# A change to a kernel

A Trainium2 kernel in raw Bass. Each change is traced through the code before it is run; then its result is given, and at the end why.

## The inputs

The reference program's inputs, by name, type and shape:

~~~text
L0_attn_x: float32 [4, 1024, 128]
L0_attn_W_Q: float32 [512, 128]
L0_attn_W_K: float32 [512, 128]
L0_attn_W_V: float32 [512, 128]
L0_attn_W_g_w: float32 [512, 128]
L0_attn_W_g_b: float32 [512]
L0_attn_W_O: float32 [128, 512]
L0_attn_decay_log: float32 [8]
L0_ffn_router_w: float32 [8, 128]
L0_ffn_w1: float32 [8, 256, 128]
L0_ffn_w2: float32 [8, 128, 256]
L1_attn_norm_w: float32 [128]
L1_attn_Win: float32 [128, 256]
L1_attn_b_in: float32 [256]
L1_attn_conv_w: float32 [256, 1, 4]
L1_attn_conv_b: float32 [256]
L1_attn_A: float32 [256, 16, 16]
L1_attn_Bm: float32 [256, 16, 1]
L1_attn_Cm: float32 [256, 1, 16]
L1_attn_Wout: float32 [256, 128]
L1_attn_b_out: float32 [128]
L1_ffn_router_w: float32 [128, 8]
L1_ffn_w1: float32 [8, 128, 512]
L1_ffn_b1: float32 [8, 512]
L1_ffn_w2: float32 [8, 512, 128]
L1_ffn_b2: float32 [8, 128]
L1_ffn_sw1: float32 [128, 512]
L1_ffn_sb1: float32 [512]
L1_ffn_sw2: float32 [512, 128]
L1_ffn_sb2: float32 [128]
~~~

## The kernel

This version passes the check below. Parts that the changes do not touch are left out, as marked.

~~~python
from contextlib import ExitStack
import numpy as np
import concourse.bass as bass
from concourse import mybir
F32 = mybir.dt.float32
U32 = mybir.dt.uint32
ALU = mybir.AluOpType
ACT = mybir.ActivationFunctionType
AX = mybir.AxisListType
P = 128
BATCH, SEQ, D = 4, 1024, 128
CHUNKS = SEQ // P
WIDE = BATCH * P
HEADS, DK = 8, 64
# ... lines 15 to 19 left out
def at(i, per_turn, k):
    return i * per_turn + k
def wide(ap, n=BATCH):
    return ap.rearrange("p (b f) -> p b f", b=n)
class Scope:
    def __init__(self, nc, ctx, name):
        self.nc, self.ctx, self.name = nc, ctx, name
    def sb(self, name, cols, parts=P):
        return self.ctx.enter_context(self.nc.sbuf_tensor(f"{self.name}_{name}", [parts, cols], F32))
    def bank(self, name):
        return self.ctx.enter_context(self.nc.psum_tensor(f"{self.name}_{name}", [P, 512], F32))
    def sem(self, name):
        return self.ctx.enter_context(self.nc.semaphore(f"{self.name}_{name}"))
TILES = BATCH * CHUNKS
# ... lines 34 to 42 left out
class Front:
    def __init__(self, S, ident, of, turns=2):
        self.ident, self.of = ident, of
        self.xn = [S.sb(f"xn{k}", WIDE) for k in range(turns)]
        self.turn = [S.bank(f"turn{k}") for k in range(turns)]
        self.filled, self.moments, self.rstd_ready, self.held = (
            S.sem(n) for n in "filled moments rstd_ready held".split())
# ... lines 50 to 61 left out
    def moments_of(self, dve, n=0, tiles=slice(0, TILES)):
        mean, var, vpe, apart = (t[:, tiles] for t in (self.of.mean, self.of.var, self.of.vpe, self.of.apart))
        by_tile = self.of.stats[:, :].rearrange("p (t s) -> p t s", s=6)
# ... lines 65 to 81 left out
    def transpose(self, pe, i, k):
        pe.wait_ge(self.normal, i + 1)
        for b in range(BATCH):
            mm = pe.transpose(self.turn[k][:, b * P:(b + 1) * P], self.xn[k][:, b * P:(b + 1) * P], self.ident[:, :])
        mm.then_inc(self.turned, 1)
def attention_phase(nc, xs, of, x, wq, wk, wv, wg, bg, wo, decay_all, decay_pair, ident_d, lag_d, causal_d, tpos_d, left_d,
                    queue, results):
    with ExitStack() as ctx:
        S = Scope(nc, ctx, "attn")
        ident, lag, causal, tpos = S.sb("ident", P), S.sb("lag", P), S.sb("causal", P), S.sb("tpos", P)
# ... lines 92 to 113 left out
        front = Front(S, ident, of, 1)
        turn, stp = front.turn[0], S.bank("stp")
# ... lines 116 to 131 left out
        def target(i, p):
# ... lines 133 to 214 left out
        def _(pool):
# ... lines 216 to 219 left out
            pool.memset(empty[:, :].rearrange("p (r f) -> p r f", f=ROW)[:, :, 0:D], 0.0).then_inc(s["zeroed"], 1)
# ... lines 221 to 243 left out
        def _(pe):
# ... lines 245 to 273 left out
            def scores(i, p, first):
# ... lines 275 to 277 left out
                for b in range(BATCH):
                    cols = slice(p * WIDE + b * P, p * WIDE + (b + 1) * P)
                    for h in range(2):
                        rows = slice(h * DK, (h + 1) * DK)
# ... lines 282 to 284 left out
            def carried(i, p, first):
# ... lines 286 to 289 left out
                for b in range(BATCH):
                    cols = slice(p * WIDE + b * P, p * WIDE + (b + 1) * P)
                    for h in range(2):
                        rows = slice(h * DK, (h + 1) * DK)
# ... lines 294 to 318 left out
            def combined(i):
                pe.wait_ge(s["yT"], at(i, 4, PAIRS + 1))
                for b in range(BATCH):
                    for p in range(PAIRS):
                        cols = slice(p * WIDE + b * P, p * WIDE + (b + 1) * P)
# ... lines 324 to 374 left out
        def _(dve):
            dve.memset(v1[:, :], 1.0)
            dve.memset(state[:, :], 0.0).then_inc(s["state"], PAIRS)
            dve.wait_ge(s["first_in"], 16)
# ... lines 379 to 392 left out
            dve.tensor_tensor(m3, m3, causal[:, :].unsqueeze(1).to_broadcast([P, HEADS, P]), ALU.mult).then_inc(s["gmul"], 1)
            dve.sem_inc(s["res"], 1)
            dve.sem_inc(s["yT"], 1)
# ... lines 396 to 404 left out
            def masked(i, p):
                dve.wait_ge(s["score"], at(i, 4, p + 1))
                dve.tensor_tensor(a[:, :].rearrange("p (h b t) -> p h b t", h=2, b=BATCH),
                                  score[:, :].rearrange("p (h b t) -> p h b t", h=2, b=BATCH),
                                  mask[:, 2 * p * P:(2 * p + 2) * P].rearrange("p (h t) -> p h t", h=2).unsqueeze(2)
                                  .to_broadcast([P, 2, BATCH, P]), ALU.mult).then_inc(s["a"], 1)
# ... lines 411 to 415 left out
            def divided(i, p, between):
# ... lines 417 to 419 left out
                dve.tensor_scalar(d3, o[:, :, :, DK], DEN_EPS, 2.0, ALU.add, ALU.mult).then_inc(s["den"], 1)
# ... lines 421 to 425 left out
                dve.tensor_tensor(y[p % 2][:, :].rearrange("p (b h j) -> p h b j", b=BATCH, h=2), o[:, :, :, 0:DK],
                                  r3.unsqueeze(3).to_broadcast([P, 2, BATCH, DK]), ALU.mult).then_inc(s["y"], 1)
            def added(i):
                dve.wait_ge(s["out"], at(i, 1, 1))
                xc = xs[:, bass.ds(i * WIDE, WIDE)]
                dve.tensor_tensor(xc, stp[:, :], xc, ALU.add).then_inc(s["res"], 1)
                dve.wait_ge(s["res"], at(i, 1, 2))
                dve.sem_inc(front.held, 1)
                of.of_chunk(dve, xs, i)
            def step(i, p, first=False, last=False):
# ... lines 436 to 439 left out
                if p == 0 and not last:
# ... lines 441 to 443 left out
                    dve.sem_inc(front.held, 1)
# ... lines 445 to 469 left out
EXPERTS = 8
HID0, HID1 = 256, 512
CAPACITY = int(np.ceil(2 * 1.25 * BATCH * SEQ / EXPERTS))
# ... lines 473 to 481 left out
def mixture_phase(nc, xs, of, name, hidden, act_fn, router, w1, w2, ident_d, rank_d, coming):
    with ExitStack() as ctx:
        S = Scope(nc, ctx, name)
        nexp = EXPERTS
        HB = hidden // P
        ident, rank = S.sb("ident", P), S.sb("rank", EXPERTS * TILES)
        R = S.sb("router", EXPERTS)
        W1, W2 = S.sb("W1", nexp * hidden), S.sb("W2", nexp * HB * P)
        XT = S.sb("XT", CHUNKS * WIDE)
        NE = EXPERTS * TILES
        logits, eq, rest = S.sb("logits", NE), S.sb("eq", NE), S.sb("rest", NE)
        masks, gates = S.sb("masks", 2 * NE), S.sb("gates", NE)
        best, second, w_a, w_b = (S.sb(n, TILES) for n in ("best", "second", "w_a", "w_b"))
        hT = [S.sb(f"hT{k}", HB * WIDE) for k in range(2)]
        xc = [S.sb(f"xc{k}", WIDE) for k in range(2)]
        gcol = S.sb("gcol", BATCH * nexp)
        front = Front(S, ident, of)
        hid = [S.bank(f"hid{k}") for k in range(3)]
        outp = [S.bank(f"outp{k}") for k in range(2)]
        s = {n: S.sem(n) for n in "loaded columns whole lg_mm lg_out chain expd recip gcol hid act outp acc".split()}
        loads = [(ident, ident_d), (rank, rank_d), (R, router)]
        late = [(W1, w1), (W2, w2)]
        late_in, coming_in = S.sem("late_in"), S.sem("coming_in")
        by_tile = lambda t: t.rearrange("p (e n) -> p e n", e=EXPERTS)
# ... lines 506 to 509 left out
        def _(sp):
            for dst, src in loads:
                sp.dma_start(dst[:, :], src).then_inc(s["loaded"], 16)
            for dst, src in late:
                sp.dma_start(dst[:, :], src).then_inc(late_in, 16)
            for dst, src in coming:
                sp.dma_start(dst[:, :], src).then_inc(coming_in, 16)
            sp.wait_ge(coming_in, 16 * len(coming))
# ... lines 518 to 521 left out
        def _(pe):
# ... lines 523 to 543 left out
            pe.wait_ge(late_in, 16 * len(late))
            with pe.Fori(0, CHUNKS) as i:
                def hidden_of(e):
                    for m in range(HB):
                        k = e * HB + m
                        pe.wait_ge(s["act"], at(i, nexp * HB, k + 1))
                        pe.matmul(hid[k % 3][:, :], W1[:, (e * HB + m) * P:(e * HB + m + 1) * P],
                                  XT[:, bass.ds(i * WIDE, WIDE)], start=True, stop=True).then_inc(s["hid"], 1)
                def output_of(e):
                    pe.wait_ge(s["act"], at(i, nexp * HB, 3 + (e + 1) * HB))
                    pe.wait_ge(s["acc"], at(i, nexp, e + 1))
                    for b in range(BATCH):
                        for m in range(HB):
                            mm = pe.matmul(outp[e % 2][:, b * P:(b + 1) * P],
                                           hT[e % 2][:, m * WIDE + b * P:m * WIDE + (b + 1) * P],
                                           W2[:, (e * HB + m) * P:(e * HB + m + 1) * P],
                                           start=(m == 0), stop=(m == HB - 1))
                    mm.then_inc(s["outp"], 1)
# ... lines 562 to 567 left out
        def _(act):
            act.sem_inc(s["lg_mm"], 2)
            act.sem_inc(s["act"], 3)
            with act.Fori(0, CHUNKS // 2) as i:
                for k in range(2):
                    act.wait_ge(front.turned, at(i, 2, k + 1))
# ... lines 574 to 576 left out
                    act.activation(xc[k][:, :], front.turn[k][:, :], ACT.Copy).then_inc(s["columns"], 1)
            act.wait_ge(s["expd"], 1)
            act.activation(w_b[:, :], w_b[:, :], ACT.Exp).then_inc(s["recip"], 1)
            with act.Fori(0, CHUNKS) as i:
                for e in range(nexp):
                    for m in range(HB):
                        k = e * HB + m
                        act.wait_ge(s["hid"], at(i, nexp * HB, k + 1))
# ... lines 585 to 589 left out
        def _(dve):
            count = [0]
            def chain(ins):
                count[0] += 1
                ins.then_inc(s["chain"], 1)
                dve.wait_ge(s["chain"], count[0])
            dve.sem_inc(s["lg_out"], 2)
            dve.sem_inc(s["acc"], 2)
# ... lines 598 to 602 left out
            def logits_kept(i, k):
                dve.wait_ge(s["lg_mm"], at(i, 2, k + 3))
                dve.tensor_copy(by_chunk(logits[:, :])[:, :, :, bass.ds(i * 2 + k, 1)],
                                wide(outp[k][:, :])[:, :, 0:EXPERTS].unsqueeze(3)).then_inc(s["lg_out"], 1)
            with dve.Fori(0, CHUNKS // 2 - 1) as i:
                for k in range(2):
                    dve.wait_ge(front.turned, at(i, 2, k + 1))
# ... lines 610 to 625 left out
            dve.tensor_tensor(w_b[:, :], second[:, :], best[:, :], ALU.subtract).then_inc(s["expd"], 1)
# ... lines 627 to 633 left out
            with dve.Fori(0, CHUNKS) as i:
                dve.wait_ge(s["acc"], at(i, nexp, 2))
                dve.tensor_copy(g3[:, :, 0:EXPERTS].unsqueeze(3), by_chunk(gates[:, :])[:, :, :, bass.ds(i, 1)]
                                ).then_inc(s["gcol"], 1)
                dve.wait_ge(s["gcol"], at(i, 1, 1))
                for e in range(nexp):
                    dve.wait_ge(s["outp"], at(i, nexp, e + 1))
                    dve.wait_ge(s["acc"], at(i, nexp, e + 2))
                    for b in range(BATCH):
                        xb = xs[:, bass.ds(i * WIDE + b * P, P)]
                        last = dve.scalar_tensor_tensor(xb, outp[e % 2][:, b * P:(b + 1) * P],
                                                        gcol[:, b * nexp + e:b * nexp + e + 1], xb, ALU.mult, ALU.add)
                    last.then_inc(s["acc"], 1)
                dve.wait_ge(s["acc"], at(i, nexp, nexp + 2))
                dve.sem_inc(front.held, 1)
                of.of_chunk(dve, xs, i)
GROUP = 2 * P
SLOT_TURNS = CAPACITY // GROUP
SLOTS = EXPERTS * CAPACITY
ROW = D + 1
# ... lines 654 to 659 stand in the diff
        S = Scope(nc, ctx, "routed")
        HB = HID1 // P
        NE = EXPERTS * TILES
        ident, rank, R = S.sb("ident", P), S.sb("rank", NE), S.sb("router", EXPERTS)
        before, restart = S.sb("before", P), S.sb("restart", 2 * NE)
        place = S.sb("place", NE)
        left, tpos = S.sb("left", 1), S.sb("tpos", P)
        lane, steps = S.sb("lane", 1), S.sb("steps", CAPACITY // P)
        position = S.sb("position", CAPACITY // P)
        second_choice = S.sb("second_choice", SLOTS // P)
        taken = S.sb("taken", EXPERTS)
        SW1, SW2, SB1, SB2 = S.sb("SW1", HID1), S.sb("SW2", HB * P), S.sb("SB1", HB), S.sb("SB2", P)
        W1, W2, B1, B2 = (S.sb("W1", EXPERTS * HID1), S.sb("W2", EXPERTS * HB * P), S.sb("B1", EXPERTS * HB),
                          S.sb("B2", EXPERTS * P))
        XN, XT = S.sb("XN", TILES * ROW), S.sb("XT", CHUNKS * WIDE)
        shared = S.sb("shared", CHUNKS * WIDE)
        logits, eq, rest = S.sb("logits", NE), S.sb("eq", NE), S.sb("rest", NE)
        masks, incl, pos = S.sb("masks", 2 * NE), S.sb("incl", 2 * NE), S.sb("pos", 2 * NE)
        ones = S.sb("ones", P)
# ... lines 679 to 700 stand in the diff
        late = [(W1, w1), (W2, w2), (B1, b1), (B2, b2)]
        by_tile = lambda t: t.rearrange("p (e n) -> p e n", e=EXPERTS)
        by_chunk = lambda t: t.rearrange("p (e b c) -> p b e c", e=EXPERTS, b=BATCH)
        by_row = lambda t: t.rearrange("p (n f) -> p n f", f=ROW)
# ... lines 705 to 714 stand in the diff
                sp.dma_start(dst[:, :], src).then_inc(s["loaded"], 16)
            for dst, src in shared_loads:
# ... lines 717 to 736 stand in the diff
        def _(pool):
            front.inverse_deviation(pool)
            with pool.Fori(0, CHUNKS // 2) as i:
                for k in range(2):
                    pool.wait_ge(front.normal, at(i, 2, k + 1))
                    pool.sem_inc(front.held, 1)
                    pool.tensor_copy(by_row(XN[:, bass.ds(i * 2 * BATCH * ROW + k * BATCH * ROW, BATCH * ROW)])[:, :, 0:D],
# ... lines 744 to 772 stand in the diff
            def logits_of(i, k):
                pe.wait_ge(s["columns"], at(i, 2, k + 1))
                pe.wait_ge(s["lg_out"], at(i, 2, k + 1))
                again = P // EXPERTS
                for b in range(BATCH):
                    mm = pe.matmul(outp[k][:, b * P:(b + 1) * P].rearrange("p (r e) -> p r e", r=again),
                                   xc[k][:, b * P:(b + 1) * P],
                                   R[:, :].unsqueeze(1).to_broadcast([P, again, EXPERTS]), start=True, stop=True)
                mm.then_inc(s["lg_mm"], 1)
            front.transpose(pe, 0, 0)
            with pe.Fori(0, CHUNKS // 2 - 1) as i:
                front.transpose(pe, i * 2 + 1, 1)
# ... lines 785 to 790 left out
            def shared_hidden(c):
                for m in range(HB):
                    if c:
                        pe.wait_ge(s["s_act"], (c - 1) * HB + m + 1)
                    pe.matmul(banks[m][:, :], SW1[:, m * P:(m + 1) * P], XT[:, c * WIDE:(c + 1) * WIDE],
                              start=True, stop=True).then_inc(s["s_hid"], 1)
            def shared_output(c):
                pe.wait_ge(s["s_act"], (c + 1) * HB)
                if c >= 2:
                    pe.wait_ge(s["s_evac"], c - 1)
                for b in range(BATCH):
                    for m in range(HB):
                        mm = pe.matmul(outp[c % 2][:, b * P:(b + 1) * P],
                                       hT[c % 2][:, m * WIDE + b * P:m * WIDE + (b + 1) * P],
                                       SW2[:, m * P:(m + 1) * P], start=(m == 0), stop=(m == HB - 1))
                mm.then_inc(s["s_outp"], 1)
            pe.wait_ge(s["shared_in"], 16 * len(shared_loads))
            pe.wait_ge(s["columns"], CHUNKS)
            pe.wait_ge(s["lg_out"], CHUNKS + 2)
            shared_hidden(0)
            shared_output(0)
# ... lines 812 to 866 stand in the diff
            with act.Fori(0, CHUNKS // 2) as i:
                for k in range(2):
                    act.wait_ge(front.turned, at(i, 2, k + 1))
                    act.activation(XT[:, bass.ds(i * 2 * WIDE + k * WIDE, WIDE)], front.turn[k][:, :], ACT.Copy)
                    act.wait_ge(s["lg_mm"], at(i, 2, k + 1))
                    act.activation(xc[k][:, :], front.turn[k][:, :], ACT.Copy).then_inc(s["columns"], 1)
            act.wait_ge(s["expd"], 1)
            act.activation(logits[:, :], logits[:, :], ACT.Exp).then_inc(s["exped"], 1)
            def shared_gate(c):
                for m in range(HB):
                    act.wait_ge(s["s_hid"], c * HB + m + 1)
                    act.activation(hT[c % 2][:, m * WIDE:(m + 1) * WIDE], banks[m][:, :], ACT.Silu,
                                   bias=SB1[:, m:m + 1]).then_inc(s["s_act"], 1)
            def shared_kept(c):
                act.wait_ge(s["s_outp"], c + 1)
                act.activation(shared[:, c * WIDE:(c + 1) * WIDE], outp[c % 2][:, :], ACT.Copy).then_inc(s["s_evac"], 1)
            act.wait_ge(s["shared_in"], 16 * len(shared_loads))
            shared_gate(0)
            shared_kept(0)
            shared_gate(1)
            for c in range(1, CHUNKS):
                if c + 1 < CHUNKS:
# ... lines 889 to 910 stand in the diff
                last.then_inc(s["scaled"], 1)
        @block.vector
        def _(dve):
            count = [0]
            def chain(ins):
                count[0] += 1
                ins.then_inc(s["chain"], 1)
                dve.wait_ge(s["chain"], count[0])
            dve.sem_inc(s["lg_out"], 2)
            chain(dve.memset(ones[:, :], 1.0))
            front.moments_of(dve)
            dve.wait_ge(front.rstd_ready, 1)
# ... lines 923 to 926 left out
            chain(dve.tensor_scalar(lane[:, :], left[:, :], -1.0, float(P - 1), ALU.mult, ALU.add))
            chain(dve.tensor_scalar(steps[:, :], tpos[:, 0:CAPACITY // P], -1.0, float(P), ALU.add, ALU.mult))
# ... lines 929 to 933 left out
            def logits_kept(i, k):
                dve.wait_ge(s["lg_mm"], at(i, 2, k + 3))
                dve.tensor_copy(by_chunk(logits[:, :])[:, :, :, bass.ds(i * 2 + k, 1)],
                                wide(outp[k][:, :])[:, :, 0:EXPERTS].unsqueeze(3)).then_inc(s["lg_out"], 1)
            with dve.Fori(0, CHUNKS // 2 - 1) as i:
                for k in range(2):
                    dve.wait_ge(front.turned, at(i, 2, k + 1))
# ... lines 941 to 952 left out
            dve.tensor_tensor(L, L, spread(best), ALU.subtract).then_inc(s["expd"], 1)
# ... lines 954 to 961 left out
            dve.sem_inc(s["masked"], 1)
            dve.wait_ge(s["prefix"], 1)
            within, totals = front.turn[0], front.turn[1]
            chain(dve.tensor_tensor_scan(incl[:, :], restart[:, :], totals[:, :], 0.0, ALU.mult, ALU.add))
            chain(dve.tensor_tensor(pos[:, :], incl[:, :], totals[:, :], ALU.subtract))
            chain(dve.tensor_tensor(pos[:, :], pos[:, :], within[:, :], ALU.add))
            chain(dve.tensor_scalar(taken[:, :], incl[:, TILES - 1:NE:TILES], float(CAPACITY), None, ALU.min))
            P2 = by_tile(pos[:, NE:])
            chain(dve.tensor_tensor(P2, P2, taken[:, :].unsqueeze(2).to_broadcast([P, EXPERTS, TILES]), ALU.add))
            chain(dve.scalar_tensor_tensor(masks[:, :], pos[:, :], float(CAPACITY), masks[:, :], ALU.is_lt, ALU.mult))
            both = lambda t: t.rearrange("p (c n) -> p c n", c=2)
            chain(dve.tensor_tensor(both(pos[:, :]), both(pos[:, :]),
                                    place[:, :].unsqueeze(1).to_broadcast([P, 2, NE]), ALU.add))
            chain(dve.tensor_tensor(pos[:, :], pos[:, :], masks[:, :], ALU.mult))
            for choice in range(2):
                chain(dve.tensor_reduce(slot_f[:, choice * TILES:(choice + 1) * TILES],
# ... lines 978 to 983 stand in the diff
                                    taken[:, :].unsqueeze(2).to_broadcast([P, EXPERTS, turns]), ALU.is_ge))
            chain(dve.tensor_scalar(second_choice[:, :], second_choice[:, :], float(BATCH * SEQ), None, ALU.mult))
            chain(dve.tensor_tensor(RS, L, M1, ALU.mult))
            chain(dve.tensor_reduce(w_a[:, :], experts_inside(RS), AX.X, ALU.add))
            chain(dve.tensor_tensor(RS, L, M2, ALU.mult))
            chain(dve.tensor_reduce(w_b[:, :], experts_inside(RS), AX.X, ALU.add))
            chain(dve.tensor_tensor(best[:, :], w_a[:, :], w_b[:, :], ALU.add))
            chain(dve.tensor_scalar(best[:, :], best[:, :], float(np.finfo(np.float32).eps), None, ALU.max))
# ... lines 992 to 1046 stand in the diff
GROUPS = D_IN // GC
HALVES = D_IN // P
SUPER = 2
REACH = SUPER * POS
SUPERS = SEQ // REACH
COLS = BATCH * SUPERS
LEVELS = 5
SCANS = 5
assert 2 ** LEVELS == REACH and 2 ** SCANS == SUPERS
AHEAD = 4
RMS_EPS = 1e-6
TRIO = 3
TRIOS = [slice(g, min(g + TRIO, GROUPS)) for g in range(0, GROUPS, TRIO)]
NT = len(TRIOS)
def state_space_phase(nc, xs, of, scratch, norm_w, win, b_in, conv_w, conv_b, AB, AC, own, wout, b_out, ident_d):
    with ExitStack() as ctx:
        S = Scope(nc, ctx, "ssm")
        PAD = TAPS - 1
        ident = S.sb("ident", P)
        NW, WIN, BIN = S.sb("NW", 1), S.sb("WIN", D_IN), S.sb("BIN", HALVES)
        CW, CB, WOUT, BOUT = S.sb("CW", HALVES * TAPS), S.sb("CB", HALVES), S.sb("WOUT", HALVES * D), S.sb("BOUT", D)
# ... lines 1068 to 1075 left out
        hn, hT = ([S.sb(f"{n}{k}", WIDE) for k in range(2)] for n in ("hn", "hT"))
        both, away, gain, shift = (S.sb(n, TILES) for n in ("both", "away", "gain", "shift"))
        front = Front(S, ident, of, 0)
# ... lines 1079 to 1095 left out
        s = {n: S.sem(n) for n in ("loaded columns_laid laid b_laid_pool lev_mm lev_b lev_c g_mm g_out g_saved "
# ... lines 1097 to 1124 left out
        def _(sp):
            for dst, src in loads:
                sp.dma_start(dst, src).then_inc(s["loaded"], 16)
            sp.wait_ge(s["g_out"], 2)
            width = POS - 1 + REACH
            sp.dma_start(scratch.rearrange("(d g n) -> d g n", d=GC, g=GROUPS), g3).then_inc(s["g_saved"], 16)
            sp.wait_ge(s["g_saved"], 16)
            for d in range(GC):
                window = bass.AP(tensor=scratch.tensor, offset=scratch.offset + d * GROUPS * width,
                                 ap=[[1, POS], [width, GROUPS], [1, REACH]])
                sp.dma_start(tw[d * POS:(d + 1) * POS, :, :], window).then_inc(s["windows"], 16)
        @block.gpsimd
        def _(pool):
# ... lines 1138 to 1154 left out
            for i in range(CHUNKS):
                xc = xs[:, i * WIDE:(i + 1) * WIDE]
                pool.wait_ge(s["kept"], i + 1)
                pool.tensor_tensor(wide(xc), wide(xc), BOUT[:, :].unsqueeze(1).to_broadcast([P, BATCH, D]),
                                   ALU.add).then_inc(s["biased"], 1)
# ... lines 1160 to 1169 left out
        def _(pe):
# ... lines 1171 to 1187 left out
            def columns(i):
                pe.wait_ge(s["hn"], i + 1)
                if i >= 2:
                    pe.wait_ge(s["hT"], i - 1)
# ... lines 1192 to 1194 left out
            def input_product(i):
                pe.wait_ge(s["hT"], i + 1)
# ... lines 1197 to 1233 left out
            for mh in range(2):
                for h in range(HALVES):
                    for jq in range(4):
# ... lines 1237 to 1240 left out
                        mm.then_inc(s["turn"], 1)
                        n1 += 1
            for mh in range(2):
                all_copied(8 * (mh + 1))
                for gq in range(GROUPS // 4):
# ... lines 1246 to 1249 left out
                    mm.then_inc(s["turn"], 1)
# ... lines 1251 to 1328 left out
            for mh in range(2):
                for gq in range(GROUPS // 4):
# ... lines 1331 to 1334 left out
                    mm.then_inc(s["turn"], 1)
                    n3 += 1
            for mh in range(2):
                rows = tb[mh].rearrange("p (h d j) -> p h j d", h=HALVES, j=POS)
                all_copied(2 * ROUND + 8 * (mh + 1))
                for h in range(HALVES):
                    for jq in range(4):
# ... lines 1342 to 1344 left out
                        mm.then_inc(s["turn"], 1)
# ... lines 1346 to 1376 left out
        def _(act):
# ... lines 1378 to 1385 left out
            def tokens(i):
                if i >= 2:
                    act.wait_ge(s["hn_turned"], i - 1)
                for b in range(BATCH):
                    n = i * BATCH + b
                    last = act.activation(hn[i % 2][:, b * P:(b + 1) * P], xs[:, n * P:(n + 1) * P], ACT.Identity,
                                          bias=away[:, n:n + 1], scale=both[:, n:n + 1])
                last.then_inc(s["hn"], 1)
            def columns(i):
# ... lines 1395 to 1397 left out
                act.activation(hT[i % 2][:, :], pb[4 + i % 2][:, :], ACT.Copy, scale=NW[:, 0:1]).then_inc(s["hT"], 1)
            def channels(i):
                for h in range(HALVES):
                    act.wait_ge(s["u_mm"], 2 * i + h + 1)
                    act.activation(u[:, h, :, i * P + PAD:(i + 1) * P + PAD], wide(pb[6 + h][:, :]), ACT.Identity,
                                   bias=BIN[:, h:h + 1]).then_inc(s["u"], 1)
                for h in range(HALVES):
                    act.wait_ge(s["u"], 2 * i + h + 1)
                    act.activation(v[:, h, :, i * P:(i + 1) * P], u[:, h, :, i * P + PAD:(i + 1) * P + PAD], ACT.Identity,
                                   bias=CB[:, h:h + 1], scale=CW[:, h * TAPS + PAD:h * TAPS + PAD + 1]
                                   ).then_inc(s["v0"], 1)
            def kept(i):
                act.wait_ge(s["hn"], i + 1)
                for b in range(BATCH):
                    n = i * BATCH + b
                    xb = xs[:, n * P:(n + 1) * P]
# ... lines 1414 to 1440 left out
            def turns(round_, of_turn):
                for n in range(ROUND):
                    if on_act(n):
                        act.wait_ge(s["turn"], round_ * ROUND + n + 1)
# ... lines 1445 to 1479 left out
            for g in range(GROUPS):
                act.wait_ge(s["y_mm"], g + 1)
                act.activation(ys[:, g, :].rearrange("p (c m) -> p m c", m=SUPER),
                               wide(pb[g % AHEAD][:, 0:SUPER * COLS], SUPER), ACT.Copy).then_inc(s["y_out"], 1)
# ... lines 1484 to 1588 left out
def build(nc, t, out):
    with ExitStack() as ctx:
        xs = ctx.enter_context(nc.sbuf_tensor("xs", [P, CHUNKS * WIDE], F32))
        of = Statistics(Scope(nc, ctx, "norm"))
        queue_in = nc.dram_tensor("queue_in", (SLOTS, ROW), F32, kind="Internal").ap()
        results = nc.dram_tensor("results", (2 * BATCH * SEQ, D), F32, kind="Internal").ap()
# ... lines 1595 to 1663 left out
~~~

## The check

Each version is built for the chip and then run in the instruction-level simulator with its race detector on. The run must end, and the outputs must be finite and agree with the reference within bounds. A version can fail by a data race, a semaphore race, a deadlock, NaN or inf, wrong values, a read of memory that it has not written, or a refusal by the build. The simulator fills memory that was never written with NaN and refuses most reads of bytes that still belong to an earlier tile.

## Change 1, to the kernel above

~~~diff
--- before.py
+++ after.py
@@ -654,6 +654,9 @@
 NOWHERE = 4.0 * BATCH * SEQ
 assert CAPACITY % GROUP == 0 and SEQ <= (SLOT_TURNS - 1) * GROUP
 SHARED_WEIGHT = 0.1
+SCATTERS = 2 * TILES
+GROUPS_OUT = SLOT_TURNS * EXPERTS
+IN_FLIGHT, KEPT_BACK = 3, 16
 def routed_phase(nc, xs, of, queue_in, results, out, router, w1, w2, b1, b2, sw1, sw2, sb1, sb2, ident_d, rank_d, before_d,
                  restart_d, place_d, left_d, tpos_d):
     with ExitStack() as ctx:
@@ -679,22 +682,26 @@
         best, second, w_a, w_b = (S.sb(n, TILES) for n in ("best", "second", "w_a", "w_b"))
         slot_f = S.sb("slot_f", 2 * TILES)
         slot = ctx.enter_context(nc.sbuf_tensor("routed_slot", [P, 2 * TILES], U32))
-        target = ctx.enter_context(nc.sbuf_tensor("routed_target", [P, 2 * EXPERTS], U32))
+        target = ctx.enter_context(nc.sbuf_tensor("routed_target", [P, 2 * KEPT_BACK], U32))
+        crossed, bound = S.sb("crossed", 2 * NE), S.sb("bound", 1)
+        scatters_f, groups_f = S.sb("scatters_f", EXPERTS), S.sb("groups_f", SLOT_TURNS)
+        scatters_due = ctx.enter_context(nc.sbuf_tensor("routed_scatters_due", [P, EXPERTS], U32))
+        groups_due = ctx.enter_context(nc.sbuf_tensor("routed_groups_due", [P, 1], U32))
         hT = [S.sb(f"hT{k}", HB * WIDE) for k in range(2)]
         xc = [S.sb(f"xc{k}", WIDE) for k in range(2)]
         rows = [S.sb(f"rows{k}", 2 * ROW) for k in range(4)]
         cols = [S.sb(f"cols{k}", GROUP) for k in range(2)]
-        outs = [S.sb(f"outs{k}", GROUP) for k in range(4)]
+        outs = [S.sb(f"outs{k}", GROUP) for k in range(KEPT_BACK)]
         back = [XN, XT]
         front = Front(S, ident, of)
         banks = [S.bank(f"hid{k}") for k in range(4)]
         outp = [S.bank(f"outp{k}") for k in range(2)]
         s = {n: S.sem(n) for n in ("loaded shared_in late_in columns kept lg_mm lg_out chain expd exped masked prefix slots "
-                                   "s_hid s_act s_outp s_evac dispatched "
+                                   "s_hid s_act s_outp s_evac due dispatched sent "
                                    "e_turned e_cols rows_read e_hid e_act e_outp e_outs weighed scaled "
-                                   "combined stored").split()}
+                                   "combined combined_pool stored").split()}
         fetched = [S.sem(f"fetched{k}") for k in range(4)]
-        saved = [S.sem(f"saved{k}") for k in range(4)]
+        written = [S.sem(f"written{k}") for k in range(IN_FLIGHT)]
         loads = [(ident, ident_d), (R, router), (rank, rank_d), (before, before_d), (restart, restart_d),
                  (place, place_d), (left, left_d), (tpos, tpos_d)]
         shared_loads = [(SW1, sw1), (SW2, sw2), (SB1, sb1), (SB2, sb2)]
@@ -705,10 +712,9 @@
         block = ctx.enter_context(nc.Block())
         out_view = out.rearrange("b (c p) f -> p c b f", p=P)
         result_view = results.rearrange("(k b c p) f -> p k c b f", k=2, b=BATCH, p=P)
-        SAVED_TURN = 16 * 2 * EXPERTS // 4
-        FETCHED_ALL, SAVED_ALL = 16 * 2 * SLOT_TURNS, SAVED_TURN * SLOT_TURNS
-        arrived = [(sem, FETCHED_ALL + 32) for sem in fetched] + [(S.sem(f"arrived{c}"), 32) for c in (4, 5)]
-        arrived += [(S.sem("arrived_last"), 64)] * 2
+        FETCHED_ALL = 16 * GROUPS_OUT // 4
+        first_in = [(sem, FETCHED_ALL + 16) for sem in fetched] + [(S.sem(f"first_in{c}"), 16) for c in range(4, CHUNKS)]
+        second_in = [S.sem(f"second_in{k}") for k in range(4)]
         @block.sync
         def _(sp):
             for dst, src in loads:
@@ -717,20 +723,25 @@
                 sp.dma_start(dst[:, :], src).then_inc(s["shared_in"], 16)
             for dst, src in late:
                 sp.dma_start(dst[:, :], src).then_inc(s["late_in"], 16)
-            sp.wait_ge(s["dispatched"], 16 * 2 * TILES)
-            with sp.Fori(0, SLOT_TURNS) as i:
-                for e in range(EXPERTS):
-                    sp.wait_ge(s["rows_read"], at(i, EXPERTS, e + 1))
-                    sp.dma_start(by_row(rows[e % 4][:, :]), queue_in[bass.ds(i * GROUP + e * CAPACITY, GROUP), :]
-                                 .rearrange("(j p) f -> p j f", p=P)).then_inc(fetched[e % 4], 16)
-            for k in range(4):
-                sp.wait_ge(saved[k], SAVED_ALL)
+            sp.wait_ge(s["due"], 2)
+            for t in range(GROUPS_OUT):
+                i, e = divmod(t, EXPERTS)
+                sp.wait_ge(s["dispatched"], sp.value_load(scatters_due[i:i + 1, e:e + 1], min_val=1, max_val=SCATTERS))
+                if t >= 4:
+                    sp.wait_ge(s["rows_read"], t - 3)
+                sp.dma_start(by_row(rows[t % 4][:, :]), queue_in[e * CAPACITY + i * GROUP:e * CAPACITY + (i + 1) * GROUP, :]
+                             .rearrange("(j p) f -> p j f", p=P)).then_inc(fetched[t % 4], 16)
+            sp.wait_ge(s["dispatched"], SCATTERS)
+            sp.wait_ge(s["sent"], sp.value_load(groups_due[0:1, 0:1], min_val=1, max_val=GROUPS_OUT))
             for c in range(CHUNKS):
-                for choice in range(2):
-                    sp.dma_start(wide(back[choice][:, c * WIDE:(c + 1) * WIDE]),
-                                 result_view[:, choice, c]).then_inc(arrived[c][0], 16)
+                sp.dma_start(wide(back[0][:, c * WIDE:(c + 1) * WIDE]), result_view[:, 0, c]).then_inc(first_in[c][0], 16)
+            sp.wait_ge(s["sent"], GROUPS_OUT)
             for c in range(CHUNKS):
-                sp.wait_ge(s["combined"], c + 1)
+                if c >= 4:
+                    sp.wait_ge(second_in[c % 4], 16)
+                sp.dma_start(wide(back[1][:, c * WIDE:(c + 1) * WIDE]), result_view[:, 1, c]).then_inc(second_in[c % 4], 16)
+            for c in range(CHUNKS):
+                sp.wait_ge(s["combined_pool" if c % 2 else "combined"], c // 2 + 1)
                 sp.dma_start(out_view[:, c], wide(xs[:, c * WIDE:(c + 1) * WIDE])).then_inc(s["stored"], 16)
             sp.wait_ge(s["stored"], 16 * CHUNKS)
         @block.gpsimd
@@ -744,29 +755,43 @@
                                      wide(front.xn[k][:, :])).then_inc(s["kept"], 1)
             pool.wait_ge(s["kept"], CHUNKS)
             pool.wait_ge(s["slots"], 2)
+            landed = [0] * IN_FLIGHT
+            def all_landed(k, what):
+                pool.wait_ge(written[k], landed[k])
+                pool.sem_inc(what, 1)
+            n = 0
             for choice in range(2):
                 for b in range(BATCH):
                     for c in range(CHUNKS):
-                        n = choice * TILES + b * CHUNKS + c
                         tile = c * BATCH + b
+                        if n >= IN_FLIGHT:
+                            all_landed(n % IN_FLIGHT, s["dispatched"])
                         pool.indirect_dma_start(queue_in, bass.IndirectOffsetOnAxis(slot[:, n:n + 1], 0),
                                                 XN[:, tile * ROW:(tile + 1) * ROW], None,
                                                 bounds_check=SLOTS - 1, oob_is_err=False
-                                                ).then_inc(s["dispatched"], 16)
-            with pool.Fori(0, SLOT_TURNS) as i:
-                for e in range(EXPERTS):
-                    pool.wait_ge(s["e_outs"], at(i, EXPERTS, 2 + e + 1))
-                    pool.sem_inc(front.held, 1)
-                    for j in range(2):
-                        pool.indirect_dma_start(results, bass.IndirectOffsetOnAxis(target[:, 2 * e + j:2 * e + j + 1], 0),
-                                                outs[e % 4][:, j * P:(j + 1) * P], None,
-                                                bounds_check=2 * BATCH * SEQ - 1, oob_is_err=False
-                                                ).then_inc(saved[e % 4], 16)
-            for c in range(CHUNKS):
+                                                ).then_inc(written[n % IN_FLIGHT], 16)
+                        landed[n % IN_FLIGHT] += 16
+                        n += 1
+            for n in range(SCATTERS, SCATTERS + IN_FLIGHT):
+                all_landed(n % IN_FLIGHT, s["dispatched"])
+            for t in range(GROUPS_OUT):
+                if t >= IN_FLIGHT:
+                    all_landed(t % IN_FLIGHT, s["sent"])
+                pool.wait_ge(s["e_outs"], t + 1)
+                for j in range(2):
+                    n = t % KEPT_BACK * 2 + j
+                    pool.indirect_dma_start(results, bass.IndirectOffsetOnAxis(target[:, n:n + 1], 0),
+                                            outs[t % KEPT_BACK][:, j * P:(j + 1) * P], None,
+                                            bounds_check=2 * BATCH * SEQ - 1, oob_is_err=False
+                                            ).then_inc(written[t % IN_FLIGHT], 16)
+                landed[t % IN_FLIGHT] += 32
+            for t in range(GROUPS_OUT, GROUPS_OUT + IN_FLIGHT):
+                all_landed(t % IN_FLIGHT, s["sent"])
+            for c in range(1, CHUNKS, 2):
                 xc_ = xs[:, c * WIDE:(c + 1) * WIDE]
-                pool.wait_ge(s["scaled"], c + 1)
+                pool.wait_ge(s["scaled"], c // 2 + 1)
                 pool.wait_ge(s["weighed"], c + 1)
-                pool.tensor_tensor(xc_, xc_, back[1][:, c * WIDE:(c + 1) * WIDE], ALU.add).then_inc(s["combined"], 1)
+                pool.tensor_tensor(xc_, xc_, back[1][:, c * WIDE:(c + 1) * WIDE], ALU.add).then_inc(s["combined_pool"], 1)
         @block.tensor
         def _(pe):
             pe.wait_ge(s["loaded"], 16 * len(loads))
@@ -812,55 +837,54 @@
             pe.wait_ge(s["masked"], 1)
             pe.matmul(front.turn[0][:, :], before[:, :], masks[:, :], start=True, stop=True)
             pe.matmul(front.turn[1][:, :], ones[:, :], masks[:, :], start=True, stop=True).then_inc(s["prefix"], 1)
+            def turned(t):
+                pe.wait_ge(fetched[t % 4], 16 * (t // 4 + 1))
+                if t >= 2:
+                    pe.wait_ge(s["e_cols"], t - 1)
+                for j in range(2):
+                    mm = pe.transpose(front.turn[t % 2][:, j * P:(j + 1) * P], rows[t % 4][:, j * ROW:j * ROW + D],
+                                      ident[:, :])
+                mm.then_inc(s["e_turned"], 1)
+            def hidden_of(t):
+                e = t % EXPERTS
+                pe.wait_ge(s["e_cols"], t + 1)
+                for h in range(HB // 2):
+                    q = t * HB // 2 + h
+                    if q >= 4:
+                        pe.wait_ge(s["e_act"], q - 3)
+                    for m in (2 * h, 2 * h + 1):
+                        mm = pe.matmul(banks[q % 4][:, (m % 2) * GROUP:(m % 2 + 1) * GROUP],
+                                       W1[:, (e * HB + m) * P:(e * HB + m + 1) * P], cols[t % 2][:, :],
+                                       start=True, stop=True)
+                    mm.then_inc(s["e_hid"], 1)
+            def output_of(t):
+                e = t % EXPERTS
+                pe.wait_ge(s["e_act"], (t + 1) * HB // 2)
+                if t >= 2:
+                    pe.wait_ge(s["e_outs"], t - 1)
+                for j in range(2):
+                    for m in range(HB):
+                        mm = pe.matmul(outp[t % 2][:, j * P:(j + 1) * P],
+                                       hT[t % 2][:, m * GROUP + j * P:m * GROUP + (j + 1) * P],
+                                       W2[:, (e * HB + m) * P:(e * HB + m + 1) * P],
+                                       start=(m == 0), stop=(m == HB - 1))
+                mm.then_inc(s["e_outp"], 1)
             shared_hidden(1)
             for c in range(1, CHUNKS):
                 if c + 1 < CHUNKS:
                     shared_hidden(c + 1)
                 shared_output(c)
             pe.wait_ge(s["late_in"], 16 * len(late))
+            turned(0)
+            turned(1)
             pe.wait_ge(s["s_evac"], CHUNKS)
-            def turned(i, e):
-                pe.wait_ge(fetched[e % 4], at(i, 16 * EXPERTS // 4, 16 * (e // 4 + 1)))
-                pe.wait_ge(s["e_cols"], at(i, EXPERTS, e + 1))
-                for j in range(2):
-                    mm = pe.transpose(front.turn[e % 2][:, j * P:(j + 1) * P], rows[e % 4][:, j * ROW:j * ROW + D],
-                                      ident[:, :])
-                mm.then_inc(s["e_turned"], 1)
-            def hidden_of(i, e):
-                pe.wait_ge(s["e_cols"], at(i, EXPERTS, 2 + e + 1))
-                for h in range(HB // 2):
-                    q = e * HB // 2 + h
-                    pe.wait_ge(s["e_act"], at(i, EXPERTS * HB // 2, q + 1))
-                    for m in (2 * h, 2 * h + 1):
-                        mm = pe.matmul(banks[q % 4][:, (m % 2) * GROUP:(m % 2 + 1) * GROUP],
-                                       W1[:, (e * HB + m) * P:(e * HB + m + 1) * P], cols[e % 2][:, :],
-                                       start=True, stop=True)
-                    mm.then_inc(s["e_hid"], 1)
-            def output_of(i, e):
-                pe.wait_ge(s["e_act"], at(i, EXPERTS * HB // 2, 4 + (e + 1) * HB // 2))
-                pe.wait_ge(s["e_outs"], at(i, EXPERTS, e + 1))
-                for j in range(2):
-                    for m in range(HB):
-                        mm = pe.matmul(outp[e % 2][:, j * P:(j + 1) * P],
-                                       hT[e % 2][:, m * GROUP + j * P:m * GROUP + (j + 1) * P],
-                                       W2[:, (e * HB + m) * P:(e * HB + m + 1) * P],
-                                       start=(m == 0), stop=(m == HB - 1))
-                mm.then_inc(s["e_outp"], 1)
-            def slot_turn(i, last):
-                for e in range(EXPERTS):
-                    hidden_of(i, e)
-                    if e + 2 < EXPERTS:
-                        turned(i, e + 2)
-                    elif not last:
-                        turned(i + 1, e + 2 - EXPERTS)
-                    if e:
-                        output_of(i, e - 1)
-                output_of(i, EXPERTS - 1)
-            turned(0, 0)
-            turned(0, 1)
-            with pe.Fori(0, SLOT_TURNS - 1) as i:
-                slot_turn(i, False)
-            slot_turn(SLOT_TURNS - 1, True)
+            for t in range(GROUPS_OUT):
+                hidden_of(t)
+                if t + 2 < GROUPS_OUT:
+                    turned(t + 2)
+                if t:
+                    output_of(t - 1)
+            output_of(GROUPS_OUT - 1)
         @block.scalar
         def _(act):
             act.sem_inc(s["lg_mm"], 2)
@@ -889,22 +913,21 @@
                     act.wait_ge(s["s_outp"], c)
                     shared_gate(c + 1)
                 shared_kept(c)
-            act.sem_inc(s["e_act"], 4)
-            act.sem_inc(s["e_outp"], 2)
             act.wait_ge(s["late_in"], 16 * len(late))
-            with act.Fori(0, SLOT_TURNS) as i:
-                for e in range(EXPERTS):
-                    act.wait_ge(s["e_outp"], at(i, EXPERTS, e + 1))
-                    for h in range(HB // 2):
-                        q = e * HB // 2 + h
-                        act.wait_ge(s["e_hid"], at(i, EXPERTS * HB // 2, 4 + q + 1))
-                        for m in (2 * h, 2 * h + 1):
-                            last = act.activation(hT[e % 2][:, m * GROUP:(m + 1) * GROUP],
-                                                  banks[q % 4][:, (m % 2) * GROUP:(m % 2 + 1) * GROUP], ACT.Silu,
-                                                  bias=B1[:, e * HB + m:e * HB + m + 1])
-                        last.then_inc(s["e_act"], 1)
-            for c in range(CHUNKS):
-                act.wait_ge(*arrived[c])
+            for t in range(GROUPS_OUT):
+                e = t % EXPERTS
+                if t >= 2:
+                    act.wait_ge(s["e_outp"], t - 1)
+                for h in range(HB // 2):
+                    q = t * HB // 2 + h
+                    act.wait_ge(s["e_hid"], q + 1)
+                    for m in (2 * h, 2 * h + 1):
+                        last = act.activation(hT[t % 2][:, m * GROUP:(m + 1) * GROUP],
+                                              banks[q % 4][:, (m % 2) * GROUP:(m % 2 + 1) * GROUP], ACT.Silu,
+                                              bias=B1[:, e * HB + m:e * HB + m + 1])
+                    last.then_inc(s["e_act"], 1)
+            for c in range(1, CHUNKS, 2):
+                act.wait_ge(second_in[c % 4], 16 * (c // 4 + 1))
                 for b in range(BATCH):
                     yb = back[1][:, c * WIDE + b * P:c * WIDE + (b + 1) * P]
                     last = act.activation(yb, yb, ACT.Copy, scale=w_b[:, b * CHUNKS + c:b * CHUNKS + c + 1])
@@ -978,6 +1001,20 @@
                                         experts_inside(by_tile(pos[:, choice * NE:(choice + 1) * NE])), AX.X, ALU.add))
             chain(dve.tensor_scalar(slot_f[:, :], slot_f[:, :], float(SLOTS), None, ALU.add))
             dve.tensor_copy(slot[:, :], slot_f[:, :]).then_inc(s["slots"], 2)
+            few = slice(0, SLOT_TURNS)
+            chain(dve.tensor_scalar(bound[few, :], lane[few, :], float(GROUP), float(GROUP), ALU.mult, ALU.add))
+            I2 = by_tile(incl[few, NE:])
+            chain(dve.tensor_tensor(I2, I2, taken[few, :].unsqueeze(2).to_broadcast([SLOT_TURNS, EXPERTS, TILES]), ALU.add))
+            chain(dve.tensor_scalar(crossed[few, :], incl[few, :], bound[few, 0:1], None, ALU.is_lt))
+            chain(dve.tensor_reduce(scatters_f[few, :], crossed[few, :].rearrange("p (k e n) -> p e k n", k=2, e=EXPERTS),
+                                    AX.XY, ALU.add))
+            chain(dve.tensor_scalar(scatters_f[few, :], scatters_f[few, :], 1.0, float(SCATTERS), ALU.add, ALU.min))
+            dve.tensor_copy(scatters_due[few, :], scatters_f[few, :]).then_inc(s["due"], 1)
+            chain(dve.tensor_reduce(bound[:, :], taken[:, :], AX.X, ALU.max))
+            chain(dve.tensor_scalar(groups_f[:, :], steps[:, 0:2 * SLOT_TURNS:2], bound[:, 0:1], float(EXPERTS), ALU.is_lt,
+                                    ALU.mult))
+            chain(dve.tensor_reduce(best[:, 0:1], groups_f[:, :], AX.X, ALU.add))
+            dve.tensor_copy(groups_due[:, :], best[:, 0:1]).then_inc(s["due"], 1)
             turns = SLOT_TURNS * 2
             chain(dve.tensor_tensor(second_choice[:, :].rearrange("p (e t) -> p e t", e=EXPERTS),
                                     position[:, :].unsqueeze(1).to_broadcast([P, EXPERTS, turns]),
@@ -992,55 +1029,55 @@
             chain(dve.reciprocal(best[:, :], best[:, :]))
             chain(dve.tensor_tensor(w_a[:, :], w_a[:, :], best[:, :], ALU.mult))
             chain(dve.tensor_tensor(w_b[:, :], w_b[:, :], best[:, :], ALU.mult))
-            for c in range(CHUNKS):
+            def shared_added(c):
                 sh, xc_ = shared[:, c * WIDE:(c + 1) * WIDE], xs[:, c * WIDE:(c + 1) * WIDE]
                 dve.wait_ge(s["s_evac"], c + 1)
                 chain(dve.tensor_tensor(wide(sh), wide(sh), SB2[:, :].unsqueeze(1).to_broadcast([P, BATCH, P]), ALU.add))
                 chain(dve.scalar_tensor_tensor(xc_, sh, SHARED_WEIGHT, xc_, ALU.mult, ALU.add))
-            dve.sem_inc(s["e_turned"], 4)
-            dve.sem_inc(s["rows_read"], 4)
-            dve.sem_inc(s["e_cols"], 2)
-            dve.sem_inc(s["e_hid"], 4)
-            dve.sem_inc(s["e_outs"], 2)
-            dve.wait_ge(s["late_in"], 16 * len(late))
             by_turn = second_choice[:, :].rearrange("p (e i j) -> p e i j", e=EXPERTS, j=2)
-            def columns_of(i, e, first=False):
-                dve.wait_ge(s["e_turned"], at(i, EXPERTS, 4 + e + 1))
-                dve.wait_ge(s["e_hid"], at(i, EXPERTS * HB // 2, (e + 1) * HB // 2))
-                dve.tensor_copy(cols[e % 2][:, :], front.turn[e % 2][:, 0:GROUP]).then_inc(s["e_cols"], 1)
-                if not first:
-                    dve.wait_ge(saved[e % 4], at(i, SAVED_TURN, SAVED_TURN // 2 * (e // 4 - 1)))
-                dve.tensor_tensor(target[:, 2 * e:2 * e + 2].unsqueeze(1), by_row(rows[e % 4][:, :])[:, :, D].unsqueeze(1),
-                                  by_turn[:, e, bass.ds(i, 1), :], ALU.add).then_inc(s["rows_read"], 1)
-            def kept_of(i, e, first):
-                dve.wait_ge(s["e_outp"], at(i, EXPERTS, 2 + e + 1))
-                if not (first and e < 4):
-                    dve.wait_ge(saved[e % 4], at(i, SAVED_TURN, SAVED_TURN // 2 * (e // 4)))
-                dve.tensor_tensor(wide(outs[e % 4][:, :], 2), wide(outp[e % 2][:, 0:GROUP], 2),
+            def columns_of(t):
+                i, e = divmod(t, EXPERTS)
+                k = t % KEPT_BACK
+                dve.wait_ge(s["e_turned"], t + 1)
+                if t >= 2:
+                    dve.wait_ge(s["e_hid"], (t - 1) * HB // 2)
+                dve.tensor_copy(cols[t % 2][:, :], front.turn[t % 2][:, 0:GROUP]).then_inc(s["e_cols"], 1)
+                if t >= KEPT_BACK:
+                    dve.wait_ge(s["sent"], t - KEPT_BACK + 1)
+                dve.tensor_tensor(target[:, 2 * k:2 * k + 2].unsqueeze(1), by_row(rows[t % 4][:, :])[:, :, D].unsqueeze(1),
+                                  by_turn[:, e, i:i + 1, :], ALU.add).then_inc(s["rows_read"], 1)
+            def kept_of(t):
+                e = t % EXPERTS
+                dve.wait_ge(s["e_outp"], t + 1)
+                dve.tensor_tensor(wide(outs[t % KEPT_BACK][:, :], 2), wide(outp[t % 2][:, 0:GROUP], 2),
                                   B2[:, e * P:(e + 1) * P].unsqueeze(1).to_broadcast([P, 2, P]), ALU.add
                                   ).then_inc(s["e_outs"], 1)
-            def slot_turn(i, first=False, last=False):
-                for e in range(EXPERTS):
-                    if e + 2 < EXPERTS:
-                        columns_of(i, e + 2, first)
-                    elif not last:
-                        columns_of(i + 1, e + 2 - EXPERTS)
-                    if e:
-                        kept_of(i, e - 1, first)
-                kept_of(i, EXPERTS - 1, first)
-            columns_of(0, 0, True)
-            columns_of(0, 1, True)
-            slot_turn(0, first=True)
-            with dve.Fori(0, SLOT_TURNS - 2) as i:
-                slot_turn(i + 1)
-            slot_turn(SLOT_TURNS - 1, last=True)
-            for c in range(CHUNKS):
-                dve.wait_ge(*arrived[c])
+            for c in range(CHUNKS - 2):
+                shared_added(c)
+            dve.wait_ge(s["late_in"], 16 * len(late))
+            columns_of(0)
+            columns_of(1)
+            for c in range(CHUNKS - 2, CHUNKS):
+                shared_added(c)
+            for t in range(GROUPS_OUT):
+                if t + 2 < GROUPS_OUT:
+                    columns_of(t + 2)
+                if t:
+                    kept_of(t - 1)
+            kept_of(GROUPS_OUT - 1)
+            def weighted(back_, w, c):
                 for b in range(BATCH):
                     xb = xs[:, c * WIDE + b * P:c * WIDE + (b + 1) * P]
-                    last = dve.scalar_tensor_tensor(xb, back[0][:, c * WIDE + b * P:c * WIDE + (b + 1) * P],
-                                                    w_a[:, b * CHUNKS + c:b * CHUNKS + c + 1], xb, ALU.mult, ALU.add)
-                last.then_inc(s["weighed"], 1)
+                    last = dve.scalar_tensor_tensor(xb, back_[:, c * WIDE + b * P:c * WIDE + (b + 1) * P],
+                                                    w[:, b * CHUNKS + c:b * CHUNKS + c + 1], xb, ALU.mult, ALU.add)
+                return last
+            for c in range(CHUNKS):
+                dve.wait_ge(*first_in[c])
+                weighted(back[0], w_a, c).then_inc(s["weighed"], 1)
+            for c in range(0, CHUNKS, 2):
+                dve.wait_ge(second_in[c % 4], 16 * (c // 4 + 1))
+                dve.wait_ge(s["weighed"], c + 1)
+                weighted(back[1], w_b, c).then_inc(s["combined"], 1)
 D_IN, STATES, TAPS = 256, 16, 4
 POS = 16
 GC = P // POS
~~~

### Trace

1. Hunks in order.
- Constants: SCATTERS = 64, GROUPS_OUT = 5*8 = 40, IN_FLIGHT = 3, KEPT_BACK = 16.
- Buffers: `target` [P, 32]; new `crossed`, `bound`, `scatters_f`, `groups_f`, `scatters_due`, `groups_due`; `outs` grows from 4 to 16. Semaphores `due`, `sent`, `combined_pool` and `written[3]` come in and `saved` goes.
- `arrived` becomes `first_in` (chunks 0 to 3 on `fetched`) and `second_in[4]`.
- SP: forty unrolled fetches gated by loaded values, then first-choice loads into XN, second-choice loads into XT, then stores.
- Pool: at most three scatters or groups in flight; odd chunks combined.
- PE, ACT and DVE: expert loops unrolled by t, with priming increments removed.
- DVE: computes the two due tables and combines even chunks.

2. Is there room? The printed routed tiles, `xs` included, come to about 43.4 thousand words per partition, some 174 KB, and the omitted statistics tiles are modest against the 208 KiB usable. PSUM holds 2 turn + 4 hid + 2 outp = 8 banks. Space closes.

3. Is `scatters_due` right? `bound` = lane*256+256 on partitions 0..4. The lane values depend on the input `left`, whose contents are unseen; 127-p fits the use. `incl` < bound counts tiles before the crossing, in scatter order n = b*CHUNKS+c. A first-choice crossing at tile 9 gives 9+1 = 10. If it is crossed there, `taken` >= bound, so the second half adds 0. If there is no first-choice crossing, 32 plus the second-choice count follows. The last bound is 1280 = CAPACITY. The minimum with 64 closes an unfilled group. The in-place change of `incl` comes after `taken` and `pos` are formed, and each dependent step is chained.

4. Is `groups_due` right? With steps 0, 256, ..., 1024, the number below the largest `taken`, times 8, is the number of groups that can hold a first choice. A largest count of 700 gives 3 turns, so 24. Results with first-choice rows lie in t < 24. `best[:, 0:1]` is scratch here, and it is fully rewritten by `w_a + w_b` before its next use. Both `due` increments come from DVE, and SP waits for 2 before any load of the tables. Register use by the forty-one `value_load` calls cannot be judged from the printed lines.

5. Pool scatters. n=0,1,2 use `written[0..2]`. At n=3 the wait is `written[0] >= 16`, then dispatched = 1. At n=30, `written[0] >= 160` proves scatter 27 and dispatched = 28. After the loop, n=64,65,66 select k=1,2,0, proving 61, 62, 63, so dispatched = 64. For groups, t=3 waits for 22*16+32 = 384 on `written[0]`. The tail 40,41,42 selects k=1,2,0 for groups 37, 38, 39, so sent = 40. Only one scatter or one pair is outstanding per semaphore, and each wait takes the full sum.

6. Removed priming. `turned(t)` waits `e_cols >= t-1`, which is copy t-2. `hidden_of` waits `e_act >= q-3`, the previous use of the bank. DVE waits `e_hid >= (t-1)*2`, the end of hidden_of(t-2). ACT waits `e_outp >= t-1`, and PE waits `e_outs >= t-1`. For t=0 and 1, the turn banks were last read by DVE's prefix work, which precedes `due`, then SP's fetch, then `fetched`. The hid and outp banks close by `pe.wait_ge(s["s_evac"], CHUNKS)`. hT's first overwrite follows `e_hid`, which follows the same wait.

7. Reuse of `outs` and `target`: columns_of(16) waits `sent >= 1`, which Pool raises at t=3 once e_outs has reached 3. columns_of(39) needs sent >= 24. kept_of(t) follows columns_of(t) on DVE, so the same wait covers `outs`. No cycle shows: Pool never needs more than kept_of(t), and DVE runs two columns ahead with sixteen slots. columns_of(0) before shared_added(6) needs PE past the shared loop, which needs only ACT.

8. Fetches: `rows_read >= t-3` gates fetch t by the consumption of group t-4. For t=4 on `fetched[0]`, PE has passed 16 and DVE has read the rows. For t=39 on `fetched[3]`, rows_read >= 36 means group 35 is done. So among fetches, each `fetched[k]` has one DMA in flight. Each reaches 10*16 = 160 = FETCHED_ALL.

9. What separates fetches 36..39 from the first-choice loads that increment the same semaphores? After fetch 39, SP executes
`sp.wait_ge(s["dispatched"], SCATTERS)` and `sp.wait_ge(s["sent"], ... groups_due ...)`, then issues `sp.dma_start(wide(back[0]...)...).then_inc(first_in[c][0], 16)` with `first_in[3][0] = fetched[3]`.
Dispatched is about the scatters into the queue and can be 64 long before. For `sent`: with groups_due = 24, it was reached well before, since rows_read >= 36 already required columns_of(35) and hence sent >= 20, and only four more groups are needed. Neither wait mentions fetch 39, and no wait on `fetched` or `rows_read >= 40` stands between.

10. Following the values: after fetch 35 is consumed, `fetched[3]` = 144. Fetch 39 adds 16 and the load of chunk 3 adds 16, both possibly in flight. PE's turned(39) waits `fetched[3] >= 16*(9+1)` = 160. The load's sixteen increments alone, or a mix of both DMAs' parts, meet it. The Trainium skill's DMA page states that completion is not FIFO per issuing engine and that two DMAs in flight on one semaphore can let a wait pass early. The wait at 160 therefore does not prove that `rows[3]` holds group 39. `fetched[0]`, [1] and [2] have the same exposure with groups 36 to 38.

11. Could the old form's guard still apply? Before, SP waited `saved[k] >= SAVED_ALL` for all four, which required every group to be fetched, computed and written. Those waits are gone, and the data-dependent `sent` value equals 40 only if some expert's first choices exceed 1024. An even split is 512 per expert, and a count up to 1024 gives at most 32 groups. Even 32 does not prove that fetches 37..39 have landed.

12. Remaining places. XN overwrite: dispatched = 64 proves every scatter has read it. XT overwrite: `sent >= 40` is after all shared products. `second_in[k]`: the chunk c >= 4 load waits 16 first, so its waits at 16 and 32 are clean. Odd combine: Pool waits `scaled` and `weighed >= c+1`. Even combine: DVE waits `weighed >= c+1`. Stores take `combined` or `combined_pool` at c//2+1. Result rows of first choices are disjoint from the second-choice scatters still in flight.

13. Weighing: the arithmetic of the due tables, ring reuse and final combination hold. The one fault is the shared `fetched[0..3]`, incremented by first-choice loads while the last fetches' waits at 160 are still open. With ordinary routing that window is open by construction, so a race detector should object at those waits. The stale rows themselves would be a later consequence. The forecast is a semaphore race.

Verdict before the run: it fails with a semaphore race (chance of passing: 22 in 100).

### Result

The version failed with a semaphore race.

~~~text
SemaphoreRace: SP (I-6854) increments semaphore 245:routed_fetched0 from 160 to 176 and is not ordered after PE (I-8613)'s wait for it >= 160, which can be met by SP (I-6806) (incremented it to 160) and also by this update: on hardware the wait may pass after either.
~~~

## Trying a fix

Steps 9 and 10 of the trace found this. The message names `fetched[0]`: I-6806 is fetch 36, I-6854 the load of chunk 0, and I-8613 PE's wait in `turned(36)`. `fetched[1]` to `fetched[3]` share the fault, so the loads need their own semaphores.

~~~diff
--- before.py
+++ after.py
@@ -713,6 +713,5 @@
         out_view = out.rearrange("b (c p) f -> p c b f", p=P)
         result_view = results.rearrange("(k b c p) f -> p k c b f", k=2, b=BATCH, p=P)
-        FETCHED_ALL = 16 * GROUPS_OUT // 4
-        first_in = [(sem, FETCHED_ALL + 16) for sem in fetched] + [(S.sem(f"first_in{c}"), 16) for c in range(4, CHUNKS)]
+        first_in = [S.sem(f"first_in{k}") for k in range(4)]
         second_in = [S.sem(f"second_in{k}") for k in range(4)]
         @block.sync
@@ -735,5 +734,7 @@
             sp.wait_ge(s["sent"], sp.value_load(groups_due[0:1, 0:1], min_val=1, max_val=GROUPS_OUT))
             for c in range(CHUNKS):
-                sp.dma_start(wide(back[0][:, c * WIDE:(c + 1) * WIDE]), result_view[:, 0, c]).then_inc(first_in[c][0], 16)
+                if c >= 4:
+                    sp.wait_ge(first_in[c % 4], 16)
+                sp.dma_start(wide(back[0][:, c * WIDE:(c + 1) * WIDE]), result_view[:, 0, c]).then_inc(first_in[c % 4], 16)
             sp.wait_ge(s["sent"], GROUPS_OUT)
             for c in range(CHUNKS):
@@ -1073,5 +1074,5 @@
                 return last
             for c in range(CHUNKS):
-                dve.wait_ge(*first_in[c])
+                dve.wait_ge(first_in[c % 4], 16 * (c // 4 + 1))
                 weighted(back[0], w_a, c).then_inc(s["weighed"], 1)
             for c in range(0, CHUNKS, 2):
~~~

Only fetches now raise `fetched`, so 160 proves the last one. Four `first_in` semaphores serve eight loads, none added to the total. SP waits for 16 before the second load on each, so that increment follows those counted by DVE's wait for 16, and no consumer is needed for progress. The chief remaining risk is a data race, hidden so far, between first-choice loads and second-choice writes still in flight to `results`. Chance of passing: 82 in 100.

The patched version stopped with an error in the simulator.

~~~text
RuntimeError: Attempt to update semaphore #139 routed_second_in0 but uncleared and last updated by attn_res
~~~

### A second try, on top of the first

The first cause stands: the race is gone, and a fault that it hid now shows. The message says that `second_in[0]` got number 139, still carrying `attn_res`'s count. The race message gave `fetched[0]` number 245. Counting on in order of allocation, `fetched` likely takes 245 to 248, `written` 249 to 251 and `first_in` 252 to 255, the last of 256. The change's three names in `s`, its `written` and its eight chunk semaphores outgrew what was left, so all four of `second_in` likely fall on used numbers. Four must go. The second-choice loads can follow on `first_in`, whose four semaphores rose without complaint: SP waits for 32, then 48, before each next load, and the consumers wait for 48 and 64.

~~~diff
--- before.py
+++ after.py
@@ -714,5 +714,4 @@
         result_view = results.rearrange("(k b c p) f -> p k c b f", k=2, b=BATCH, p=P)
         first_in = [S.sem(f"first_in{k}") for k in range(4)]
-        second_in = [S.sem(f"second_in{k}") for k in range(4)]
         @block.sync
         def _(sp):
@@ -739,7 +738,6 @@
             sp.wait_ge(s["sent"], GROUPS_OUT)
             for c in range(CHUNKS):
-                if c >= 4:
-                    sp.wait_ge(second_in[c % 4], 16)
-                sp.dma_start(wide(back[1][:, c * WIDE:(c + 1) * WIDE]), result_view[:, 1, c]).then_inc(second_in[c % 4], 16)
+                sp.wait_ge(first_in[c % 4], 16 * (c // 4 + 2))
+                sp.dma_start(wide(back[1][:, c * WIDE:(c + 1) * WIDE]), result_view[:, 1, c]).then_inc(first_in[c % 4], 16)
             for c in range(CHUNKS):
                 sp.wait_ge(s["combined_pool" if c % 2 else "combined"], c // 2 + 1)
@@ -929,5 +927,5 @@
                     last.then_inc(s["e_act"], 1)
             for c in range(1, CHUNKS, 2):
-                act.wait_ge(second_in[c % 4], 16 * (c // 4 + 1))
+                act.wait_ge(first_in[c % 4], 16 * (c // 4 + 3))
                 for b in range(BATCH):
                     yb = back[1][:, c * WIDE + b * P:c * WIDE + (b + 1) * P]
@@ -1077,5 +1075,5 @@
                 weighted(back[0], w_a, c).then_inc(s["weighed"], 1)
             for c in range(0, CHUNKS, 2):
-                dve.wait_ge(second_in[c % 4], 16 * (c // 4 + 1))
+                dve.wait_ge(first_in[c % 4], 16 * (c // 4 + 3))
                 dve.wait_ge(s["weighed"], c + 1)
                 weighted(back[1], w_b, c).then_inc(s["combined"], 1)
~~~

Four semaphores fewer keep the routed phase off the used numbers. Each `first_in` carries four loads, to 16, 32, 48 and 64, and SP waits out each before the next, so DVE's and ACT's waits meet only counted increments. SP's waits need landed DMAs alone, so no cycle arises. Left are the assumption that no later allocation needs a fresh number, and a data race on `results` or wrong values that the stops have hidden. Chance of passing: 86 in 100.

The patched version passed the check.

The pass bears out both causes; the patched version was not run on a chip. The numbers 246 to 255 were counted on the guess that they follow 245 in order. The message showed a used number only for `second_in[0]`, not for all four. It cures both faults: none of the four `fetched` semaphores is shared any more, and the four of `second_in` are gone. It gives up overlap: a load now waits for the one before it on its `first_in` semaphore.

## Why change 1 failed

An increment that could also meet a wait must be ordered after that wait, or after the increments which the wait counted. The first half is in the race message; the second is also enough for a wait for at least a count. Before the change, `sp.wait_ge(saved[k], SAVED_ALL)` for all four k put every group's output, and so PE's fetch waits, before the loads.

The second fault concerns semaphore numbers. The Trainium skill gives a NeuronCore 256 semaphores. By the second message, one that takes over an earlier phase's number while that still carries a count must be cleared before it is raised. The kernel before the change had seven fewer in this phase: `saved` had four and `arrived` made three, against three in `written`, eight for the chunks and three new names in `s`.

A chip is exposed to the first fault too: the DMA page says two in-flight DMAs on one semaphore can fill a wait before the earlier has fully landed. PE could transpose stale `rows[0]`, and DVE could take stale targets from it. That damage was not run.

The trace in hindsight. Steps 9 and 10 decided the race and hold in that: no wait separates the last fetches from the first-choice loads on `fetched[0..3]`.

Step 9 is false in "it was reached well before", said of `sent` = 24. `rows_read >= 36` requires columns_of(35), which waits for 35-16+1 = 20, so only 20 is guaranteed; 24 may still be pending. The race stands, since 24 does not order PE's wait either.

Step 2 counted SBUF words and PSUM banks but no semaphores, and so missed the second fault. Step 12 found the counts of `second_in` clean, which they were; its number was not. Step 3 rested on the unseen `left` input, and step 4 left the register use of 41 `value_load` calls open. The patched version keeps both and passes the check.

To carry over. When a full-drain wait before a DMA phase is replaced by a data-dependent count, check every semaphore that the new phase reuses: an increment of the new phase that could also meet a consumer wait of the old phase must be ordered after that wait, or after the increments which that wait counted. Count the semaphores as well as the memory: one that falls on an earlier phase's uncleared number is refused.
